# A change to a kernel

A Trainium2 kernel in Tile for eight cores. Each change is traced through the code before it is run; then its result is given, and at the end why.

## The inputs

From the reference program:

~~~python
kernel_name = 'mk_prb_d1_jaxref_r4_0938ef'
~~~

The reference program's inputs, by name, type and shape, before any split over the cores:

~~~text
L0_attn_x: bfloat16 [2, 4096, 256]
L0_attn_norm_w: bfloat16 [256]
L0_attn_in_proj_w: bfloat16 [1024, 256]
L0_attn_conv_w: bfloat16 [512, 1, 4]
L0_attn_conv_b: bfloat16 [512]
L0_attn_x_proj_w: bfloat16 [48, 512]
L0_attn_dt_proj_w: bfloat16 [512, 16]
L0_attn_dt_proj_b: bfloat16 [512]
L0_attn_A_log: bfloat16 [512, 16]
L0_attn_D_param: bfloat16 [512]
L0_attn_out_proj_w: bfloat16 [256, 512]
L0_ffn_gate_w: bfloat16 [8, 256]
L0_ffn_w1: bfloat16 [8, 512, 256]
L0_ffn_w2: bfloat16 [8, 256, 512]
L0_ffn_w3: bfloat16 [8, 512, 256]
~~~

## The kernel

This version passes the check below. Lines that stand in the diff are not repeated here, as marked.

~~~python
import contextlib
import numpy as np
import concourse.bass as bass
from concourse import mybir
G8 = [list(range(8))]
F32 = mybir.dt.float32
BF = mybir.dt.bfloat16
AL = mybir.AluOpType
AF = mybir.ActivationFunctionType
ET = mybir.EngineType
PSUM = bass.MemoryType.PSUM
DRAM = bass.MemoryType.DRAM
NCH = 4
K = 512
# ... lines 15 to 21 stand in the diff
    return {
        "L0_attn_conv_w": (q, None, None),
        "L0_attn_conv_b": (q,),
        "L0_attn_x_proj_w": (None, q),
        "L0_attn_dt_proj_w": (q, None),
        "L0_attn_dt_proj_b": (q,),
        "L0_attn_A_log": (q, None),
        "L0_attn_D_param": (q,),
        "L0_ffn_w1": (e, None, None),
        "L0_ffn_w2": (e, None, None),
        "L0_ffn_w3": (e, None, None),
    }
def kernel(tc, ins, outs):
    nc = tc.nc
    out = outs[0]
    I = {k.replace("L0_attn_", "").replace("L0_ffn_", ""): v for k, v in ins.items()}
    V, S, P, T = nc.vector, nc.scalar, nc.gpsimd, nc.tensor
    es = contextlib.ExitStack()
    with es:
        es.enter_context(tc.manual_schedule(engines={ET.PE, ET.Activation, ET.DVE, ET.Pool}))
        def pool(name, bufs, **kw):
            return es.enter_context(tc.tile_pool(name=name, bufs=bufs, **kw))
        cp = pool("const", 1)
        w1p = pool("work1", 1)
        wk = pool("work", 2)
        dram = pool("dram", 1, space=DRAM)
        psG = pool("psG", 3, space=PSUM)
        psB = pool("psB", 2, space=PSUM)
        psY = pool("psY", 1, space=PSUM)
        setup_stack = contextlib.ExitStack()
        sp = setup_stack.enter_context(tc.tile_pool(name="setup", bufs=1))
        def pg(shape, dt=F32):
            return psG.tile(shape, dt, name="pg", tag="pg")
        pid = nc.sync.partition_id()
        bt, qt = pid // 4, pid % 4
        bpe = T.partition_id() // 4
        def allgather(pairs):
            with tc.collective(replica_groups=G8, shared_outs=[p[0] for p in pairs], sems=1) as cc:
                (recv,) = cc.sems
                inc = 0
# ... lines 62 to 109 stand in the diff
        r1 = cp.tile([128, NCH, 2], F32, name="r1")
        E1, E2 = 1e-5, float(np.finfo(np.float32).eps)
        xst = {}
        xgs = {}
        def stats(c0, c1):
            for c in range(c0, c1):
                for b in range(2):
                    st = wk.tile([128, 6], F32, name="bst")
                    V.bn_stats(st[:], xo[:, c, b, :])
                    V.bn_aggr(mv[:, c, b, :], st[:])
            sl = slice(c0, c1)
            V.tensor_scalar(ssc[:, sl], mv[:, sl, :, 1], 1.0 + E2, E1 * E2, AL.mult, AL.add)
            V.tensor_scalar(r1[:, sl], mv[:, sl, :, 1], E1, None, AL.add)
            S.activation(ssc[:, sl], ssc[:, sl], AF.Sqrt)
            S.activation(r1[:, sl], r1[:, sl], AF.Sqrt)
            V.reciprocal(ssc[:, sl], ssc[:, sl])
            V.reciprocal(r1[:, sl], r1[:, sl])
        def xs_prep(c):
            xs = sp.tile([128, 2, 256], BF, name="xs")
            for b in range(2):
                V.tensor_scalar(xs[:, b, :], xo[:, c, b, :], mv[:, c, b, 0:1], ssc[:, c, b:b + 1], AL.subtract, AL.mult)
            ps = pg([128, 4, 128], BF)
            for b in range(2):
                for h in range(2):
                    T.transpose(ps[:, b * 2 + h, :], xs[:, b, h * 128:(h + 1) * 128], identb[:])
            t = cp.tile([128, 8, 64], BF, name=f"xst{c}")
            V.tensor_copy(t[:].rearrange("p (x a) k -> p x a k", a=2), ps[:].rearrange("p x (k a) -> p x a k", a=2))
            xst[c] = t
        def xs_gather(c):
            if c > 0:
                tail = w1p.tile([128, 8, 2], BF, name="tail")
                V.tensor_copy(tail[:], xgs[c - 1][:, :, K:K + 2])
            xg = w1p.tile([128, 8, 2 + K], BF, name="xg")
            if c == 0:
                V.memset(xg[:, :, 0:2], 0.0)
            else:
# ... lines 146 to 191 stand in the diff
            v = xgs[c][:].rearrange("p (b y) k -> p b y k", b=2)
# ... lines 193 to 199 stand in the diff
                for dlt in range(4):
                    s_, off = TAPS[a][dlt]
                    for h in range(2):
# ... lines 203 to 213 stand in the diff
            pat = "R p f -> S (R p) f"
            allgather([(g[i][:], sv[16 * i:16 * i + 16, :], pat, "repeat") for i in range(3)])
            D[c]["g"] = g
        def pre_z(c):
            sz = wk.tile([128, 2, K], BF, name="sz")
            for a in range(2):
                ps = pg([128, K])
                for h in range(2):
# ... lines 222 to 270 stand in the diff
            for s in range(SG):
# ... lines 272 to 312 stand in the diff
            if g == 0:
                d["y"] = [psY.tile([128, K], F32, name=f"y{a}") for a in range(2)]
                for a in range(2):
# ... lines 316 to 336 stand in the diff
            fin = w1p.tile([128, 2, 256], BF, name="fin")
            ps = pg([128, 2, 256])
# ... lines 339 to 348 stand in the diff
            d = D.setdefault(("m", c), {})
            dwb = w1p.tile([128, 8, 256], BF, name="dwb")
            nc.sync.dma_start(out=dwb[:], in_=dwd[:, c * 256:(c + 1) * 256].unsqueeze(0).broadcast_to([128, 8, 256]))
            d["dwb"] = dwb
            d["ym"] = psY.tile([128, 2, 256], F32, name="ym")
        def moe_y(c, e):
            d = D[("m", c)]
            for m in range(2):
# ... lines 357 to 374 stand in the diff
                        col = wo_ + h * 512 + i * 128
# ... lines 376 to 485 stand in the diff
            for h in range(2):
                T.transpose(ps[:, h * 128:(h + 1) * 128], wo[:, h, q * 128:(q + 1) * 128], identb[:])
            V.tensor_copy(woT[:, q, :], ps[:])
        for c in range(2, NCH):
# ... lines 490 to 533 stand in the diff
~~~

## The check

Each version is built for the chip and then run in the instruction-level simulator with its race detector on. The run must end, and the outputs must be finite and agree with the reference within bounds. A version can fail by a data race, a semaphore race, a deadlock, NaN or inf, wrong values, a read of memory that it has not written, or a refusal by the build. The simulator fills memory that was never written with NaN and refuses most reads of bytes that still belong to an earlier tile. Tile gives a tile its slot at its first write; tiles of one tag take their slots in the order in which the code first writes them, while other ready work may be reordered; a deadlock over slots is found when the kernel is built. The race detector takes semaphore waits and drains, with what follows from them, as order. Queue order serves between TensorE's matmuls and transposes, except in the row-tile case below; on another engine it does not order a compute instruction's write after an earlier compute instruction's read, whatever the distance. It also counts as data races, when nothing orders them, two engines on one PSUM bank and 32-partition quadrant, reads included; two matmuls from different row tiles of one tiling mode into one bank and quadrant; and two Pool instructions in which different Q7 cores both read or both write the same 16 partitions, the cores being counted from each operand's start partition. A wait on an engine's compute instruction covers its earlier compute instructions. Most reads of SBUF or PSUM bytes last written under another tensor's name are refused, padding included.

## Change 1, to the kernel above

~~~diff
--- before.py
+++ after.py
@@ -15,7 +15,6 @@
 SG = 2
 NG = 16 // SG
 LOOK = 4
-BURST = 2
 def input_shard_spec():
     q = ("core_b", "hbm")
     e = ("core_a", "core_b", "hbm")
@@ -62,48 +61,58 @@
                 for o, i, pat, kind in pairs:
                     inc += cc.remote_dma_broadcast_einops(o, i, remote_sem=recv, **{kind: pat})
                 cc.wait_inc(recv, inc, acquire=[p[0] for p in pairs])
-        xo = cp.tile([128, NCH, 2, 256], BF, name="xo")
-        xsrc = I["x"].rearrange("b (c r p) d -> p r c b d", c=NCH, r=8)
-        for c in range(NCH):
-            nc.sync.dma_start(out=xo[:, c], in_=xsrc[:, bass.ds(pid, 1), c].rearrange("p o b d -> p (o b) d"))
         p_ = np.arange(128)
         msk = np.stack([(p_ // 64 == b).astype(np.float32) for b in range(2)])
         cst = np.concatenate([np.eye(128), (p_[:, None] % 16 == np.arange(16)[None, :])], axis=1).astype(np.float32)
         cstT = nc.inline_tensor(cst, name="cstT")
         mskT = nc.inline_tensor(msk, name="mskT")
+        xo = cp.tile([128, NCH, 2, 256], BF, name="xo")
+        xsrc = I["x"].rearrange("b (c r p) d -> p r c b d", c=NCH, r=8)
+        def ldx(c):
+            nc.sync.dma_start(out=xo[:, c], in_=xsrc[:, bass.ds(pid, 1), c].rearrange("p o b d -> p (o b) d"))
+        def load(shape, src, name, eng):
+            t = sp.tile(shape, BF, name=name)
+            eng.dma_start(out=t[:], in_=src)
+            return t
+        ldx(0)
         cstf = cp.tile([128, 144], F32, name="cstf")
         S.dma_start(out=cstf[:], in_=cstT[:])
         identf, self_ = cstf[:, 0:128], cstf[:, 128:144]
+        warm = cp.tile([1, 1], F32, name="warm")
+        V.memset(warm[:], 1.0)
+        S.activation(warm[:], warm[:], AF.Sqrt)
         wx = sp.tile([128, 2, 256], BF, name="wx")
         nc.sync.dma_start(out=wx[:, 0, :], in_=I["in_proj_w"][bass.ds(qt * 128, 128), :])
         nc.sync.dma_start(out=wx[:, 1, :], in_=I["in_proj_w"][bass.ds(qt * 128 + 512, 128), :])
-        mask = cp.tile([128, 1], F32, name="mask")
-        nc.sync.dma_start(out=mask[:], in_=mskT[bass.ds(bt, 1), :].rearrange("o p -> p o"))
-        def load(shape, src, name):
-            t = sp.tile(shape, BF, name=name)
-            S.dma_start(out=t[:], in_=src)
-            return t
+        convw_ = load([128, 4], I["conv_w"].rearrange("p o j -> p (o j)"), "convw_", S)
+        normw_ = load([128, 2], I["norm_w"].rearrange("(h p) -> p h", p=128), "normw_", S)
+        w1 = sp.tile([128, 4, 256], BF, name="w1")
+        w3 = sp.tile([128, 4, 256], BF, name="w3")
+        w2 = sp.tile([128, 2, 512], BF, name="w2")
+        wo = sp.tile([128, 2, 512], BF, name="wo")
+        nc.sync.dma_start(out=w1[:], in_=I["w1"].rearrange("o (i p) d -> p (o i) d", p=128))
+        for c in range(1, NCH):
+            ldx(c)
+        def late_loads():
+            r = {}
+            r["convb"] = load([128, 1], I["conv_b"].rearrange("(p o) -> p o", o=1), "convb_", S)
+            r["xpw"] = load([48, 128], I["x_proj_w"][:, :], "xpw", S)
+            r["dtw"] = load([128, 16], I["dt_proj_w"][:, :], "dtw", S)
+            r["gw"] = load([8, 256], I["gate_w"][:, :], "gw_", S)
+            S.dma_start(out=w3[:], in_=I["w3"].rearrange("o (i p) d -> p (o i) d", p=128))
+            nc.sync.dma_start(out=w2[:], in_=I["w2"].rearrange("o (h p) i -> p (o h) i", p=128))
+            mask = cp.tile([128, 1], F32, name="mask")
+            nc.sync.dma_start(out=mask[:], in_=mskT[bass.ds(bt, 1), :].rearrange("o p -> p o"))
+            r["mask"] = mask
+            r["dtb"] = load([128, 1], I["dt_proj_b"].rearrange("(p o) -> p o", o=1), "dtb_", nc.sync)
+            r["alog"] = load([128, 16], I["A_log"][:, :], "alog_", nc.sync)
+            r["dvec"] = load([128, 1], I["D_param"].rearrange("(p o) -> p o", o=1), "dvec_", nc.sync)
+            nc.sync.dma_start(out=wo[:], in_=I["out_proj_w"].rearrange("(h p) i -> p h i", p=128))
+            return r
         def tof32(t, shape, name):
             t2 = cp.tile(shape, F32, name=name)
             V.tensor_copy(t2[:], t[:])
             return t2
-        convw_ = load([128, 4], I["conv_w"].rearrange("p o j -> p (o j)"), "convw_")
-        convb_ = load([128, 1], I["conv_b"].rearrange("(p o) -> p o", o=1), "convb_")
-        normw_ = load([128, 2], I["norm_w"].rearrange("(h p) -> p h", p=128), "normw_")
-        xpw = load([48, 128], I["x_proj_w"][:, :], "xpw")
-        dtw = load([128, 16], I["dt_proj_w"][:, :], "dtw")
-        dtb_ = load([128, 1], I["dt_proj_b"].rearrange("(p o) -> p o", o=1), "dtb_")
-        alog_ = load([128, 16], I["A_log"][:, :], "alog_")
-        dvec_ = load([128, 1], I["D_param"].rearrange("(p o) -> p o", o=1), "dvec_")
-        gw_ = load([8, 256], I["gate_w"][:, :], "gw_")
-        w1 = sp.tile([128, 4, 256], BF, name="w1")
-        w3 = sp.tile([128, 4, 256], BF, name="w3")
-        w2 = sp.tile([128, 2, 512], BF, name="w2")
-        wo = sp.tile([128, 2, 512], BF, name="wo")
-        S.dma_start(out=w1[:], in_=I["w1"].rearrange("o (i p) d -> p (o i) d", p=128))
-        S.dma_start(out=w3[:], in_=I["w3"].rearrange("o (i p) d -> p (o i) d", p=128))
-        S.dma_start(out=w2[:], in_=I["w2"].rearrange("o (h p) i -> p (o h) i", p=128))
-        S.dma_start(out=wo[:], in_=I["out_proj_w"].rearrange("(h p) i -> p h i", p=128))
         identb = cp.tile([128, 128], BF, name="identb")
         mv = cp.tile([128, NCH, 2, 2], F32, name="mv")
         ssc = cp.tile([128, NCH, 2], F32, name="ssc")
@@ -146,46 +155,75 @@
                 V.tensor_copy(xg[:, :, 0:2], tail[:])
             allgather([(xg[:, :, 2:2 + K].rearrange("p x (r k) -> p x r k", r=8), xst[c][:], "R p x k -> S p x R k", "repeat")])
             xgs[c] = xg
+        V.tensor_copy(identb[:], identf)
         stats(0, 1)
-        V.tensor_copy(identb[:], identf)
+        L = late_loads()
+        mask = L["mask"]
         xs_prep(0)
         xs_gather(0)
         convw = tof32(convw_, [128, 4], "convw")
-        convb = tof32(convb_, [128, 1], "convb")
         normw = tof32(normw_, [128, 2], "normw")
         wxf = sp.tile([128, 5, 256], F32, name="wxf")
         for dlt in range(4):
             V.tensor_scalar(wxf[:, dlt, :], wx[:, 0, :], convw[:, 3 - dlt:4 - dlt], None, AL.mult)
-        V.tensor_copy(wxf[:, 4, :], wx[:, 1, :])
+        P.tensor_copy(wxf[:, 4, :], wx[:, 1, :])
         wT = cp.tile([128, 2, 5, 128], BF, name="wT")
-        for h in range(2):
-            for lo, hi in ((0, 4), (4, 5)):
+        for lo, hi in ((0, 4), (4, 5)):
+            for h in range(2):
                 ps = pg([128, 4, 128])
                 for k in range(lo, hi):
                     T.transpose(ps[:, k - lo, :], wxf[:, k, h * 128:(h + 1) * 128], identf)
                 V.tensor_scalar(wT[:, h, lo:hi, :], ps[:, :hi - lo, :], normw[:, h:h + 1], None, AL.mult)
         xpT = cp.tile([128, 48], BF, name="xpT")
         ps = pg([128, 48], BF)
-        T.transpose(ps[:], xpw[:], identb[:48, :48])
+        T.transpose(ps[:], L["xpw"][:], identb[:48, :48])
         V.tensor_copy(xpT[:], ps[:])
-        dtr = sp.tile([128, 8, 16], BF, name="dtr")
-        V.tensor_copy(dtr[:], dtw[:, None, :].broadcast_to([128, 8, 16]))
+        convb = tof32(L["convb"], [128, 1], "convb")
+        stats(1, NCH)
+        wst = sp.tile([128, 3072], BF, name="wst")
+        def wst13(n):
+            wsrc = (w1, w3)[n]
+            for h in range(2):
+                ps = pg([128, 512], BF)
+                for i in range(4):
+                    T.transpose(ps[:, i * 128:(i + 1) * 128], wsrc[:, i, h * 128:(h + 1) * 128], identb[:])
+                V.tensor_copy(wst[:, n * 1024 + h * 512:n * 1024 + (h + 1) * 512], ps[:])
+        def wst2():
+            for i2 in range(2):
+                ps = pg([128, 512], BF)
+                for i1 in range(2):
+                    i = i2 * 2 + i1
+                    for h in range(2):
+                        T.transpose(ps[:, i1 * 256 + h * 128:i1 * 256 + (h + 1) * 128], w2[:, h, i * 128:(i + 1) * 128], identb[:])
+                V.tensor_copy(wst[:, 2048 + i2 * 512:2048 + (i2 + 1) * 512], ps[:])
+        wall = cp.tile([128, 8, 3072], BF, name="wall")
+        def wall_gather(k3):
+            allgather([(wall[:, :, k3 * 1024:(k3 + 1) * 1024], wst[:, k3 * 1024:(k3 + 1) * 1024], "R p f -> S p R f", "repeat")])
+        wst13(0)
+        wall_gather(0)
+        def late_weights():
+            dtr = sp.tile([128, 8, 16], BF, name="dtr")
+            V.tensor_copy(dtr[:], L["dtw"][:, None, :].broadcast_to([128, 8, 16]))
+            ps = pg([128, 128], BF)
+            T.transpose(ps[:], dtr[:].rearrange("p a b -> p (a b)"), identb[:])
+            V.tensor_scalar(dtsel[:], ps[:], mask[:], None, AL.mult)
+            V.memset(bsel[:], 0.0)
+            V.tensor_scalar(bsel[:, 0, 0:16], self_, mask[:], None, AL.mult)
+            V.tensor_scalar(bsel[:, 1, 32:48], self_, mask[:], None, AL.mult)
+            V.tensor_copy(dtb[:], L["dtb"][:])
+            V.tensor_copy(dvec[:], L["dvec"][:])
+            V.tensor_scalar(diagD[:], identf, dvec[:], None, AL.mult)
+            V.memset(ones16[:], 1.0)
+            V.memset(carry[:], 0.0)
+            V.tensor_copy(alog[:], L["alog"][:])
         dtsel = cp.tile([128, 128], BF, name="dtsel")
-        ps = pg([128, 128], BF)
-        T.transpose(ps[:], dtr[:].rearrange("p a b -> p (a b)"), identb[:])
-        V.tensor_scalar(dtsel[:], ps[:], mask[:], None, AL.mult)
-        bsel = cp.tile([128, 16], BF, name="bsel")
-        V.tensor_scalar(bsel[:], self_, mask[:], None, AL.mult)
-        dtb = tof32(dtb_, [128, 1], "dtb")
-        dvec = tof32(dvec_, [128, 1], "dvec")
+        bsel = cp.tile([128, 2, 48], BF, name="bsel")
+        dtb = cp.tile([128, 1], F32, name="dtb")
+        dvec = cp.tile([128, 1], F32, name="dvec")
         diagD = cp.tile([128, 128], BF, name="diagD")
-        V.tensor_scalar(diagD[:], identf, dvec[:], None, AL.mult)
         ones16 = cp.tile([16, 128], BF, name="ones16")
-        V.memset(ones16[:], 1.0)
         carry = cp.tile([128, 16], BF, name="carry")
-        V.memset(carry[:], 0.0)
-        alog = tof32(alog_, [128, 16], "alog")
-        stats(1, NCH)
+        alog = cp.tile([128, 16], F32, name="alog")
         D = {}
         TAPS = [[(0, 0), (1, -1), (0, -1), (1, -2)], [(1, 0), (0, 0), (1, -1), (0, -1)]]
         def xrhs(c, h, a, off):
@@ -193,7 +231,7 @@
             return v[:, bass.ds(bpe, 1), h * 2 + a, 2 + off:2 + off + K].rearrange("p o k -> p (o k)")
         def pre_u(c):
             u = wk.tile([128, 2, K], BF, name="u")
-            stage = w1p.tile([48, 2, K], BF, name="stage")
+            D[c] = dict(u=u)
             for a in range(2):
                 ps = pg([128, K])
                 n = 0
@@ -203,11 +241,16 @@
                         T.matmul(ps[:], wT[:, h, dlt, :], xrhs(c, h, s_, off), start=(n == 0), stop=(n == 7))
                         n += 1
                 S.activation(u[:, a, :], ps[:], AF.Silu, bias=convb[:])
+        def pre_x(c):
+            stage = w1p.tile([48, 2, K], BF, name="stage")
             for a in range(2):
                 ps = pg([48, K])
-                T.matmul(ps[:], xpT[:], u[:, a, :], start=True, stop=True)
-                V.tensor_copy(stage[:, a, :], ps[:])
-            D[c] = dict(u=u, stage=stage)
+                T.matmul(ps[:], xpT[:], D[c]["u"][:, a, :], start=True, stop=True)
+                if a == 0:
+                    V.tensor_copy(stage[:, a, :], ps[:])
+                else:
+                    S.copy(stage[:, a, :], ps[:])
+            D[c]["stage"] = stage
         def pre_g(c):
             sv = D[c]["stage"][:].rearrange("p a k -> p (a k)")
             g = [w1p.tile([128, 2 * K], BF, name=n) for n in ("dtg", "Bg", "Cg")]
@@ -222,49 +265,57 @@
                     T.matmul(ps[:], wT[:, h, 4, :], xrhs(c, h, a, 0), start=(h == 0), stop=(h == 1))
                 S.activation(sz[:, a, :], ps[:], AF.Silu)
             D[c]["sz"] = sz
-        def pre_d(c):
+        def pre_dt(c):
             d = D[c]
-            dtg, Bg, Cg = d["g"]
-            bs = w1p.tile([16, 2, K], BF, name="bs")
-            cs = w1p.tile([16, 2, K], BF, name="cs")
-            scr = dram.tile([2, 16, 2 * K], BF, name=f"scr{c}")
-            for i, (src, dst) in enumerate(((Bg, bs), (Cg, cs))):
-                for a in range(2):
-                    ps = pg([16, K])
-                    T.matmul(ps[:], bsel[:], src[:, a * K:(a + 1) * K], start=True, stop=True)
-                    V.tensor_copy(dst[:, a, :], ps[:])
-                nc.sync.dma_start(out=scr[i], in_=dst[:].rearrange("p a k -> p (a k)"))
             delta = wk.tile([128, 2, K], F32, name="delta")
             for a in range(2):
                 ps = pg([128, K])
-                T.matmul(ps[:], dtsel[:], dtg[:, a * K:(a + 1) * K], start=True, stop=True)
+                T.matmul(ps[:], dtsel[:], d["g"][0][:, a * K:(a + 1) * K], start=True, stop=True)
                 S.activation(delta[:, a, :], ps[:], AF.Softplus, bias=dtb[:])
             d01 = wk.tile([128, K], F32, name="d01")
             P.tensor_tensor(d01[:], delta[:, 0, :], delta[:, 1, :], AL.add)
+            d.update(delta=delta, d01=d01)
+        def pre_bc(c):
+            d = D[c]
+            sb = w1p.tile([48, 2, K], BF, name="sb")
+            scr = dram.tile([2, 16, 2 * K], BF, name=f"scr{c}")
+            for a in range(2):
+                ps = pg([48, K])
+                for i in range(2):
+                    T.matmul(ps[:], bsel[:, i, :], d["g"][1 + i][:, a * K:(a + 1) * K], start=(i == 0), stop=(i == 1))
+                V.tensor_copy(sb[:, a, :], ps[:])
+            for i in range(2):
+                nc.sync.dma_start(out=scr[i], in_=sb[32 * i:32 * i + 16].rearrange("p a k -> p (a k)"))
+            d.update(sb=sb, scr=scr)
+        def pre_w(c):
+            d = D[c]
             w = wk.tile([128, 2, K], BF, name="w")
-            V.tensor_tensor(w[:], delta[:], d["u"][:], AL.mult)
+            V.tensor_tensor(w[:], d["delta"][:], d["u"][:], AL.mult)
             bc = w1p.tile([16, K], BF, name="bc")
-            V.tensor_tensor(bc[:], bs[:, 0, :], cs[:, 0, :], AL.mult)
+            V.tensor_tensor(bc[:], d["sb"][0:16, 0, :], d["sb"][32:48, 0, :], AL.mult)
             ps = pg([128, K])
             T.matmul(ps[:], ones16[:], bc[:], start=True, stop=True)
             t1 = wk.tile([128, K], BF, name="t1")
             V.tensor_tensor(t1[:], ps[:], w[:, 0, :], AL.mult)
-            d.update(scr=scr, delta=delta, d01=d01, w=w, t1=t1)
+            d.update(w=w, t1=t1)
         R = {}
-        def ld(G):
-            c, g = divmod(G, NG)
-            r = R.setdefault(G, {})
-            for i, n in enumerate(("Bb", "Cb")):
-                t = wk.tile([128, SG, 2, K], BF, name=n)
-                nc.sync.dma_start(
-                    out=t[:].rearrange("p s a k -> p (s a k)"),
-                    in_=D[c]["scr"][i, g * SG:(g + 1) * SG, :].rearrange("s t -> (s t)").unsqueeze(0).broadcast_to([128, SG * 2 * K]))
-                r[n] = t
-        def stA(G):
-            if G >= NCH * NG or "a01" in R.get(G, {}):
+        def ld(G, i):
+            if G >= NT or D.get(G // NG, {}).get("scr") is None or (i, G) in R:
                 return
             c, g = divmod(G, NG)
-            r = R.setdefault(G, {})
+            t = wk.tile([128, SG, 2, K], BF, name=("Bb", "Cb")[i])
+            nc.sync.dma_start(
+                out=t[:].rearrange("p s a k -> p (s a k)"),
+                in_=D[c]["scr"][i, g * SG:(g + 1) * SG, :].rearrange("s t -> (s t)").unsqueeze(0).broadcast_to([128, SG * 2 * K]))
+            R[(i, G)] = t
+        nextA = [0]
+        def fillA(G, n):
+            while n and nextA[0] < NT and nextA[0] <= G + LOOK and "d01" in D.get(nextA[0] // NG, {}):
+                stA(nextA[0])
+                nextA[0] += 1
+                n -= 1
+        def stA(G):
+            c, g = divmod(G, NG)
             d = D[c]
             a01 = wl.tile([128, SG, 2, K], BF, name="a01")
             ap = wl.tile([128, SG, K], F32, name="ap")
@@ -272,41 +323,42 @@
                 sc = negA[:, g * SG + s:g * SG + s + 1]
                 S.activation(a01[:, s, :, :], d["delta"][:], AF.Exp, scale=sc)
                 S.activation(ap[:, s, :], d["d01"][:], AF.Exp, scale=sc)
-            r.update(a01=a01, ap=ap)
+            R[G] = dict(a01=a01, ap=ap)
         def stB(G):
-            if G >= NCH * NG:
-                return
             c, g = divmod(G, NG)
-            ld(G)
+            ld(G, 0)
             r = R[G]
-            d = D[c]
             b = w1p.tile([128, SG, 2, K], BF, name="b")
-            V.tensor_tensor(b[:], d["w"][:, None, :, :].broadcast_to([128, SG, 2, K]), r["Bb"][:], AL.mult)
+            V.tensor_tensor(b[:], D[c]["w"][:, None, :, :].broadcast_to([128, SG, 2, K]), R[(0, G)][:], AL.mult)
             pp = w1p.tile([128, SG, K], BF, name="pp")
             V.tensor_tensor(pp[:], r["a01"][:, :, 1, :], b[:, :, 0, :], AL.mult)
-            r["pb"] = []
-            for s in range(SG):
-                pb = psB.tile([128, K], F32, name="pb")
-                T.matmul(pb[:], identb[:], b[:, s, 1, :], start=True, stop=False)
-                T.matmul(pb[:], identb[:], pp[:, s, :], start=False, stop=True)
-                r["pb"].append(pb)
-        def stC(G):
-            c, g = divmod(G, NG)
+            r.update(b=b, pp=pp, pb=[])
+        def stBp(G, s):
+            r = R[G]
+            pb = psB.tile([128, K], F32, name="pb")
+            T.matmul(pb[:], identb[:], r["b"][:, s, 1, :], start=True, stop=False)
+            T.matmul(pb[:], identb[:], r["pp"][:, s, :], start=False, stop=True)
+            r["pb"].append(pb)
+        def stC(G, s):
+            g = G % NG
             r = R[G]
             s0 = g * SG
-            H = wk.tile([128, SG, 2 + K], BF, name="H")
-            P.tensor_copy(H[:, :, 1], carry[:, s0:s0 + SG])
-            for s in range(SG):
-                V.tensor_tensor_scan(H[:, s, 2:2 + K], r["ap"][:, s, :], r["pb"][s][:], carry[:, s0 + s:s0 + s + 1], AL.mult, AL.add)
+            if s == 0:
+                r["H"] = wk.tile([128, SG, 2 + K], BF, name="H")
+                P.tensor_copy(r["H"][:, :, 1], carry[:, s0:s0 + SG])
+            V.tensor_tensor_scan(r["H"][:, s, 2:2 + K], r["ap"][:, s, :], r["pb"][s][:], carry[:, s0 + s:s0 + s + 1], AL.mult, AL.add)
+        def stD(G):
+            g = G % NG
+            r = R[G]
+            H = r["H"]
+            s0 = g * SG
             g5 = wk.tile([128, SG, K], BF, name="g5")
             P.tensor_tensor(g5[:], r["a01"][:, :, 0, :], H[:, :, 1:1 + K], AL.mult)
             P.tensor_copy(carry[:, s0:s0 + SG], H[:, :, 1 + K])
             q1 = wk.tile([128, SG, K], BF, name="q1")
-            P.tensor_tensor(q1[:], H[:, :, 2:2 + K], r["Cb"][:, :, 1, :], AL.mult)
+            P.tensor_tensor(q1[:], H[:, :, 2:2 + K], R[(1, G)][:, :, 1, :], AL.mult)
             r.update(g5=g5, q1=q1)
         def stE(G):
-            if G < 0:
-                return
             c, g = divmod(G, NG)
             r = R[G]
             d = D[c]
@@ -316,21 +368,21 @@
                     T.matmul(d["y"][a][:], diagD[:], d["u"][:, a, :], start=True, stop=False)
                 T.matmul(d["y"][0][:], identb[:], d["t1"][:], start=False, stop=False)
             q0 = wk.tile([128, SG, K], BF, name="q0")
-            V.tensor_tensor(q0[:], r["g5"][:], r["Cb"][:, :, 0, :], AL.mult)
-            for a, q in ((0, q0), (1, r["q1"])):
+            V.tensor_tensor(q0[:], r["g5"][:], R[(1, G)][:, :, 0, :], AL.mult)
+            for a, q in ((1, r["q1"]), (0, q0)):
                 for s in range(SG):
                     T.matmul(d["y"][a][:], identb[:], q[:, s, :], start=False, stop=(g == NG - 1 and s == SG - 1))
-            if g == NG - 1:
-                finish(c)
         def finish(c):
             d = D[c]
             ys = w1p.tile([128, 8, 64, 2], BF, name="ys")
-            for a in range(2):
+            for a in (1, 0):
                 V.tensor_tensor(ys[:, :, :, a], d["y"][a][:].rearrange("p (r k) -> p r k", r=8),
                                 d["sz"][:, a, :].rearrange("p (r k) -> p r k", r=8), AL.mult)
+            d["ys"] = ys
+        def finish_x(c):
             yr = w1p.tile([128, 8, 128], BF, name="yr")
-            allgather([(yr[:], ys[:].rearrange("p r k a -> p r (k a)"), "R p S f -> S p R f", "rearrange")])
-            d["yr"] = yr
+            allgather([(yr[:], D[c]["ys"][:].rearrange("p r k a -> p r (k a)"), "R p S f -> S p R f", "rearrange")])
+            D[c]["yr"] = yr
         def finish2(c):
             d = D[c]
             yr = d["yr"]
@@ -339,10 +391,12 @@
             for b in range(2):
                 for q in range(4):
                     T.matmul(ps[:, b, :], yr[:, 4 * b + q, :], woT[:, q, :], start=(q == 0), stop=(q == 3))
-            V.tensor_tensor(fin[:], ps[:], d["fb"][:], AL.add)
+            V.tensor_tensor(fin[:], ps[:], D[("fb", c)][:], AL.add)
             fa = dram.tile([8, 128, 512], BF, name=f"fa{c}")
             allgather([(fa[:].rearrange("r p f -> p r f"), fin[:].rearrange("p b d -> p (b d)"), "R p f -> S p R f", "repeat")])
-            fav = fa[:].rearrange("r p (b d) -> (r p) b d", b=2)
+            d["fa"] = fa
+        def store(c):
+            fav = D[c]["fa"][:].rearrange("r p (b d) -> (r p) b d", b=2)
             for b in range(2):
                 nc.sync.dma_start(out=out[b, c * 1024:(c + 1) * 1024, :], in_=fav[:, b, :])
         def moe_begin(c):
@@ -357,18 +411,23 @@
                 for i in range(4):
                     T.matmul(d["ym"][:, m, :], d["act"][e][:, i, m * 128:(m + 1) * 128], wall[:, e, 2048 + i * 256:2048 + (i + 1) * 256],
                              start=(e == 0 and m == 0 and i == 0), stop=(e == 7 and m == 1 and i == 3), skip_group_check=True)
-        def moe_unit(c, n):
+        def moe_x3(c, e):
+            d = D[("m", c)]
+            x3 = wk.tile([128, 2, 256], BF, name="x3")
+            P.tensor_tensor(x3[:], xTb[:, :, c * 256:(c + 1) * 256], d["dwb"][:, e, :].unsqueeze(1).broadcast_to([128, 2, 256]), AL.mult)
+            d[("x3", e)] = x3
+        def moe_h(n_):
+            c, n = divmod(n_, 16)
+            if n == 0:
+                moe_begin(c)
+                moe_x3(c, 0)
             d = D[("m", c)]
             e, i2 = divmod(n, 2)
-            xt = xTb[:, :, c * 256:(c + 1) * 256]
             if i2 == 0:
-                x3 = wk.tile([128, 2, 256], BF, name="x3")
-                V.tensor_tensor(x3[:], xt, d["dwb"][:, e, :].unsqueeze(1).broadcast_to([128, 2, 256]), AL.mult)
-                d["x3"] = x3
                 d.setdefault("act", {})[e] = wk.tile([128, 4, 256], BF, name="act")
             ps1 = pg([128, 2, 256])
             ps3 = pg([128, 2, 256])
-            for ps, wo_, xx in ((ps1, 0, xt), (ps3, 1024, d["x3"][:])):
+            for ps, wo_, xx in ((ps1, 0, xTb[:, :, c * 256:(c + 1) * 256]), (ps3, 1024, d[("x3", e)][:])):
                 for ii in range(2):
                     i = i2 * 2 + ii
                     for h in range(2):
@@ -376,110 +435,141 @@
                         T.matmul(ps[:, ii, :], wall[:, e, col:col + 128], xx[:, h, :], start=(h == 0), stop=(h == 1))
             sl = wk.tile([128, 2, 256], BF, name="sl")
             S.activation(sl[:], ps1[:], AF.Silu)
-            V.tensor_tensor(d["act"][e][:, i2 * 2:i2 * 2 + 2, :], ps3[:], sl[:], AL.mult)
-            if n % 2 == 0 and n > 0:
-                moe_y(c, e - 1)
-        def moe_end(c):
+            h3 = None
+            if n % 2 == 1:
+                h3 = wk.tile([128, 2, 256], BF, name="h3")
+                S.copy(h3[:], ps3[:])
+            d[("u", n)] = (sl, h3, ps3)
+            if i2 == 1 and e < 7:
+                moe_x3(c, e + 1)
+        def moe_m(n_):
+            c, n = divmod(n_, 16)
             d = D[("m", c)]
-            moe_y(c, 7)
-            fb = w1p.tile([128, 2, 256], F32, name="fb")
-            for b in range(2):
-                V.tensor_scalar(fb[:, b, :], xo[:, c, b, :], mv[:, c, b, 0:1], r1[:, c, b:b + 1], AL.subtract, AL.mult)
-            V.tensor_tensor(fb[:], fb[:], xo[:, c], AL.add)
-            V.tensor_tensor(fb[:], fb[:], d["ym"][:], AL.add)
-            D[c]["fb"] = fb
-        pre_u(0)
-        pre_g(0)
-        pre_z(0)
+            e, i2 = divmod(n, 2)
+            sl, h3, ps3 = d[("u", n)]
+            V.tensor_tensor(d["act"][e][:, i2 * 2:i2 * 2 + 2, :], (h3 if h3 is not None else ps3)[:], sl[:], AL.mult)
+        def moe_o(n_):
+            c, n = divmod(n_, 16)
+            if n % 2 == 1:
+                moe_y(c, n // 2)
+            if n == 15:
+                d = D[("m", c)]
+                fb = w1p.tile([128, 2, 256], F32, name="fb")
+                for b in range(2):
+                    P.tensor_scalar(fb[:, b, :], xo[:, c, b, :], mv[:, c, b, 0:1], r1[:, c, b:b + 1], AL.subtract, AL.mult)
+                P.tensor_tensor(fb[:], fb[:], xo[:, c], AL.add)
+                V.tensor_tensor(fb[:], fb[:], d["ym"][:], AL.add)
+                D[("fb", c)] = fb
+        cur = {"h": 0, "m": 0, "o": 0}
+        def units_h(k):
+            for _ in range(k):
+                if cur["h"] < 16 * NCH:
+                    moe_h(cur["h"])
+                    cur["h"] += 1
+        def units_m(lag):
+            while cur["m"] < cur["h"] - lag:
+                moe_m(cur["m"])
+                cur["m"] += 1
+        def units_o(lag):
+            while cur["o"] < cur["m"] - lag:
+                moe_o(cur["o"])
+                cur["o"] += 1
+        NT = NCH * NG
+        gT = sp.tile([128, 2, 8], F32, name="gT")
         gw = sp.tile([8, 256], F32, name="gw")
-        V.tensor_copy(gw[:], gw_[:])
-        gT = sp.tile([128, 2, 8], F32, name="gT")
+        V.tensor_copy(gw[:], L["gw"][:])
         ps = pg([128, 2, 8])
         for h in range(2):
             T.transpose(ps[:, h, :], gw[:, h * 128:(h + 1) * 128], identf[:8, :8])
         V.tensor_copy(gT[:], ps[:])
-        wst = sp.tile([128, 3072], BF, name="wst")
-        for n, wsrc in ((0, w1), (1, w3)):
-            for h in range(2):
-                ps = pg([128, 512], BF)
-                for i in range(4):
-                    T.transpose(ps[:, i * 128:(i + 1) * 128], wsrc[:, i, h * 128:(h + 1) * 128], identb[:])
-                V.tensor_copy(wst[:, n * 1024 + h * 512:n * 1024 + (h + 1) * 512], ps[:])
-        for i2 in range(2):
-            ps = pg([128, 512], BF)
-            for i1 in range(2):
-                i = i2 * 2 + i1
-                for h in range(2):
-                    T.transpose(ps[:, i1 * 256 + h * 128:i1 * 256 + (h + 1) * 128], w2[:, h, i * 128:(i + 1) * 128], identb[:])
-            V.tensor_copy(wst[:, 2048 + i2 * 512:2048 + (i2 + 1) * 512], ps[:])
-        wall = cp.tile([128, 8, 3072], BF, name="wall")
-        negA = cp.tile([128, 16], F32, name="negA")
-        pre_d(0)
-        S.activation(negA[:], alog[:], AF.Exp)
-        V.tensor_scalar(negA[:], negA[:], -1.0, None, AL.mult)
+        xnf = {}
+        for m in range(8):
+            c, b = divmod(m, 2)
+            xnf[m] = sp.tile([128, 256], F32, name=f"xnf{m % 4}")
+            if m < 4:
+                P.tensor_scalar(xnf[m][:], xo[:, c, b, :], mv[:, c, b, 0:1], r1[:, c, b:b + 1], AL.subtract, AL.mult)
+        wst13(1)
+        wst2()
+        pre_u(0)
+        pre_x(0)
+        pre_g(0)
+        pre_z(0)
         xs_prep(1)
-        xs_gather(1)
-        for k3 in range(3):
-            allgather([(wall[:, :, k3 * 1024:(k3 + 1) * 1024], wst[:, k3 * 1024:(k3 + 1) * 1024], "R p f -> S p R f", "repeat")])
+        late_weights()
         xTb = cp.tile([128, 2, 1024], BF, name="xTb")
         lg = cp.tile([128, 8, 8], F32, name="lg")
         for m in range(8):
             c, b = divmod(m, 2)
-            xnf = sp.tile([128, 256], F32, name="xnf")
-            V.tensor_scalar(xnf[:], xo[:, c, b, :], mv[:, c, b, 0:1], r1[:, c, b:b + 1], AL.subtract, AL.mult)
+            if m >= 4:
+                P.tensor_scalar(xnf[m][:], xo[:, c, b, :], mv[:, c, b, 0:1], r1[:, c, b:b + 1], AL.subtract, AL.mult)
             ps = pg([128, 2, 128])
             for h in range(2):
-                T.transpose(ps[:, h, :], xnf[:, h * 128:(h + 1) * 128], identf)
-            xTf = sp.tile([128, 2, 128], F32, name="xTf")
-            V.tensor_copy(xTf[:], ps[:])
-            V.tensor_copy(xTb[:, :, m * 128:(m + 1) * 128], xTf[:])
+                T.transpose(ps[:, h, :], xnf[m][:, h * 128:(h + 1) * 128], identf)
+            xTf = wk.tile([128, 2, 128], F32, name="h3")
+            S.copy(xTf[:], ps[:])
+            V.tensor_copy(xTb[:, :, m * 128:(m + 1) * 128], ps[:])
             ps = pg([128, 8])
             for h in range(2):
                 T.matmul(ps[:], xTf[:, h, :], gT[:, h, :], start=(h == 0), stop=(h == 1))
             V.tensor_copy(lg[:, m, :], ps[:])
-        t8 = sp.tile([128, 8, 8], F32, name="t8")
-        for m in range(8):
-            V.max(t8[:, m, :], lg[:, m, :])
-        ab = sp.tile([128, 8, 8], F32, name="ab")
-        V.tensor_scalar(ab[:], lg[:], -1.0, None, AL.mult)
-        V.tensor_tensor(ab[:], ab[:], lg[:], AL.max)
-        eq1 = sp.tile([128, 8, 8], F32, name="eq1")
-        dw = sp.tile([128, 8, 8], F32, name="dw")
-        for k in range(2):
-            tk = t8[:, :, k:k + 1].broadcast_to([128, 8, 8])
-            df = sp.tile([128, 8, 8], F32, name=f"df{k}")
-            fm = sp.tile([128, 8, 8], F32, name=f"fm{k}")
-            ex = sp.tile([128, 8, 8], F32, name=f"ex{k}")
-            sm = sp.tile([128, 8], F32, name=f"sm{k}")
-            V.tensor_tensor(df[:], lg[:], tk, AL.subtract)
-            V.tensor_tensor(fm[:], ab[:], tk, AL.max)
-            V.tensor_scalar(fm[:], fm[:], -0.02, None, AL.mult)
-            V.tensor_tensor(fm[:], df[:], fm[:], AL.is_ge)
-            if k == 1:
-                ne = sp.tile([128, 8, 8], F32, name="ne")
-                V.tensor_scalar(ne[:], eq1[:], -1.0, 1.0, AL.mult, AL.add)
-                V.tensor_tensor(fm[:], fm[:], ne[:], AL.mult)
-                V.tensor_scalar(df[:], df[:], 0.0, None, AL.min)
-            S.activation(ex[:], df[:], AF.Exp)
-            V.tensor_tensor(ex[:], ex[:], fm[:], AL.mult)
-            V.reduce_sum(sm[:], ex[:], axis=mybir.AxisListType.X)
-            V.reciprocal(sm[:], sm[:])
-            eq = eq1 if k == 0 else sp.tile([128, 8, 8], F32, name="eq2")
-            V.tensor_tensor(eq[:], lg[:], tk, AL.is_equal)
-            sb = sm[:].unsqueeze(2).broadcast_to([128, 8, 8])
-            if k == 0:
-                V.tensor_tensor(dw[:], eq[:], sb, AL.mult)
-            else:
-                V.tensor_tensor(ex[:], eq[:], sb, AL.mult)
-                V.tensor_tensor(dw[:], dw[:], ex[:], AL.add)
-        dwT = sp.tile([8, 1024], BF, name="dwT")
-        for m4 in range(2):
-            ps = pg([8, 512])
-            for m in range(4):
-                T.transpose(ps[:, m * 128:(m + 1) * 128], dw[:, m4 * 4 + m, :], identf)
-            V.tensor_copy(dwT[:, m4 * 512:(m4 + 1) * 512], ps[:])
-        dwd = dram.tile([8, 1024], BF, name="dwd")
-        nc.sync.dma_start(out=dwd[:], in_=dwT[:])
+        pre_dt(0)
+        negA = cp.tile([128, 16], F32, name="negA")
+        S.activation(negA[:], alog[:], AF.Exp)
+        pre_bc(0)
+        V.tensor_scalar(negA[:], negA[:], -1.0, None, AL.mult)
+        ld(0, 0)
+        ld(0, 1)
+        xs_gather(1)
+        pre_w(0)
+        ld(1, 0)
+        wall_gather(1)
+        wall_gather(2)
+        def router():
+            t8 = sp.tile([128, 8, 8], F32, name="t8")
+            for m in range(8):
+                V.max(t8[:, m, :], lg[:, m, :])
+            ab = sp.tile([128, 8, 8], F32, name="ab")
+            V.tensor_scalar(ab[:], lg[:], -1.0, None, AL.mult)
+            V.tensor_tensor(ab[:], ab[:], lg[:], AL.max)
+            eq1 = sp.tile([128, 8, 8], F32, name="eq1")
+            dw = sp.tile([128, 8, 8], F32, name="dw")
+            for k in range(2):
+                tk = t8[:, :, k:k + 1].broadcast_to([128, 8, 8])
+                df = sp.tile([128, 8, 8], F32, name=f"df{k}")
+                fm = sp.tile([128, 8, 8], F32, name=f"fm{k}")
+                ex = sp.tile([128, 8, 8], F32, name=f"ex{k}")
+                sm = sp.tile([128, 8], F32, name=f"sm{k}")
+                V.tensor_tensor(df[:], lg[:], tk, AL.subtract)
+                V.tensor_tensor(fm[:], ab[:], tk, AL.max)
+                V.tensor_scalar(fm[:], fm[:], -0.02, None, AL.mult)
+                V.tensor_tensor(fm[:], df[:], fm[:], AL.is_ge)
+                if k == 1:
+                    ne = sp.tile([128, 8, 8], F32, name="ne")
+                    V.tensor_scalar(ne[:], eq1[:], -1.0, 1.0, AL.mult, AL.add)
+                    V.tensor_tensor(fm[:], fm[:], ne[:], AL.mult)
+                    V.tensor_scalar(df[:], df[:], 0.0, None, AL.min)
+                S.activation(ex[:], df[:], AF.Exp)
+                V.tensor_tensor(ex[:], ex[:], fm[:], AL.mult)
+                V.reduce_sum(sm[:], ex[:], axis=mybir.AxisListType.X)
+                V.reciprocal(sm[:], sm[:])
+                eq = eq1 if k == 0 else sp.tile([128, 8, 8], F32, name="eq2")
+                V.tensor_tensor(eq[:], lg[:], tk, AL.is_equal)
+                sb = sm[:].unsqueeze(2).broadcast_to([128, 8, 8])
+                if k == 0:
+                    V.tensor_tensor(dw[:], eq[:], sb, AL.mult)
+                else:
+                    V.tensor_tensor(ex[:], eq[:], sb, AL.mult)
+                    V.tensor_tensor(dw[:], dw[:], ex[:], AL.add)
+            dwT = sp.tile([8, 1024], BF, name="dwT")
+            for m4 in range(2):
+                ps = pg([8, 512])
+                for m in range(4):
+                    T.transpose(ps[:, m * 128:(m + 1) * 128], dw[:, m4 * 4 + m, :], identf)
+                V.tensor_copy(dwT[:, m4 * 512:(m4 + 1) * 512], ps[:])
+            dwd = dram.tile([8, 1024], BF, name="dwd")
+            nc.sync.dma_start(out=dwd[:], in_=dwT[:])
+            return dwd
+        dwd = router()
         woT = cp.tile([128, 4, 256], BF, name="woT")
         for q in range(4):
             ps = pg([128, 256], BF)
@@ -490,44 +580,64 @@
             xs_prep(c)
         setup_stack.close()
         wl = pool("look", LOOK, reuse_waits="tile")
-        NT = NCH * NG
-        stA(0)
-        stA(1)
+        UN = [[0, 0, 3, 0, 4, 4, 3, 0], [3, 3, 2, 0, 3, 4, 3, 0], [2, 3, 2, 0, 3, 4, 2, 0], [3, 3, 2, 0, 3, 3, 2, 0]]
+        AN = [2, 2, 2, 2, 0, 0, 2, 2]
+        fillA(-1, 2)
         stB(0)
-        def step(G, look=2):
+        stBp(0, 0)
+        stBp(0, 1)
+        for G in range(NT):
             c, g = divmod(G, NG)
-            if look:
-                if (G + look) // NG == c or (G + look) // NG in D and "delta" in D[(G + look) // NG]:
-                    stA(G + look)
-            stB(G + 1)
-            stC(G)
-            stE(G - 1)
-            if g == 1 and c > 0:
+            nx = c + 1 < NCH
+            k = UN[c][g]
+            ld(G + 2, 0)
+            ld(G + 1, 1)
+            if g == 0 and nx:
+                pre_u(c + 1)
+            if G + 1 < NT:
+                stB(G + 1)
+            k1 = (k + 1) // 2
+            units_h(k1)
+            stC(G, 0)
+            units_m(2)
+            if G + 1 < NT:
+                stBp(G + 1, 0)
+            units_h(k - k1)
+            units_m(2)
+            stC(G, 1)
+            stD(G)
+            if G + 1 < NT:
+                stBp(G + 1, 1)
+            units_o(1)
+            if g == 1 and nx:
+                pre_g(c + 1)
+            if g == 2 and nx:
+                pre_z(c + 1)
+                pre_dt(c + 1)
+            if G > 0:
+                stE(G - 1)
+            if g == 0 and nx:
+                pre_x(c + 1)
+            if g == 0 and c > 0:
+                finish(c - 1)
+                finish_x(c - 1)
+            units_m(1 if k else 0)
+            if AN[g] and (c or g >= 3 or True):
+                fillA(G, AN[g])
+            if not k:
+                units_o(0)
+            if g == 2 and nx:
+                pre_bc(c + 1)
+            if g == 3 and nx:
+                pre_w(c + 1)
+            if g == 3 and c > 0:
                 finish2(c - 1)
-        for c in range(NCH):
-            for g in range(NG):
-                G = c * NG + g
-                if g == BURST:
-                    for L in range(2, LOOK):
-                        stA(G + L - 1)
-                    if c + 1 < NCH:
-                        pre_u(c + 1)
-                        pre_g(c + 1)
-                        pre_z(c + 1)
-                    moe_begin(c)
-                    for n in range(6):
-                        moe_unit(c, n)
-                    step(G, 0)
-                elif g == BURST + 1:
-                    for n in range(6, 16):
-                        moe_unit(c, n)
-                    moe_end(c)
-                    if c + 1 < NCH:
-                        pre_d(c + 1)
-                    if c + 2 < NCH:
-                        xs_gather(c + 2)
-                    step(G, 2)
-                else:
-                    step(G, 2)
+            if g == 5 and c > 0:
+                store(c - 1)
+            if g == 4 and c + 2 < NCH:
+                xs_gather(c + 2)
         stE(NT - 1)
+        finish(NCH - 1)
+        finish_x(NCH - 1)
         finish2(NCH - 1)
+        store(NCH - 1)
~~~

### Trace

1. Hunks in diff order.
 - `BURST` is dropped.
 - Loads: x chunks go through `ldx`. Small loads are split between the S and sync queues, with `late_loads` returning a dict `L`. `warm` [1,1] is new.
 - Weight preparation: `wst13`, `wst2`, `wall_gather`, `late_weights`. `bsel` becomes [128,2,48].
 - `pre_u` is split into `pre_u`/`pre_x`. `pre_d` is split into `pre_dt`/`pre_bc`/`pre_w`; `sb` [48,2,K] replaces `bs` and `cs`.
 - `ld(G, i)`, `fillA` with `nextA`, `stB`/`stBp`, `stC(G, s)`/`stD`/`stE`: pools `wl` (4 slots), `psB` (2 banks), `wk` (2 slots).
 - `finish`, `finish_x`, `finish2` and `store` are separated.
 - `moe_unit` is split into `moe_h`, `moe_m`, `moe_o`: tags `x3`, `sl`, `h3`, `act` (`wk`, 2 slots) and `pg` (3 banks).
 - The main loop is rewritten with `UN`, `AN` and the lags.

2. Loads. `L = late_loads()` precedes every `L[...]` read, and `mask = L["mask"]` precedes `late_weights()`. `w3` is written there before `wst13(1)`, and `w2` before `wst2()`. `identb` is copied before `xs_prep(0)`. `bsel`, `dtb`, `carry` and `alog` are filled by `late_weights()`, called before `pre_dt(0)` and `S.activation(negA[:], alog[:], AF.Exp)`. Each name has a writer first, so this closes.

3. `sb` bytes. Is any row of `sb` unwritten? `V.memset(bsel[:], 0.0)` and the two selector writes make all 48 stationary columns defined. The matmul writes 48 rows, and `V.tensor_copy(sb[:, a, :], ps[:])` copies them all. The data is good. However, `V.tensor_tensor(bc[:], d["sb"][0:16, 0, :], d["sb"][32:48, 0, :], AL.mult)` has two SBUF inputs starting at partitions 0 and 32. The Trainium skill's VectorE page says the compiler back end compares those starts and refuses such a `tensor_tensor`, and that the pair can hang with a later exposed instruction. Tile inserts waits for the hang. Whether this check's build runs the refusing pass is not printed, so H stays possible.

4. `fillA` against `wl` (4 slots). `fillA(-1, 2)` makes groups 0 and 1. G=0 makes 2, 3; G=1 makes 4, 5; G=2 makes 6 (bound 6); G=3 makes 7; G=4, 5 make none; G=6 makes 8, 9 if `d01` of chunk 1 exists, which `pre_dt(1)` gave at G=2. `stB(G + 1)` always finds `R[G + 1]`. Group G+4 is written after `stD(G)`, the last reader of `a01` of G. At the last trip, `nextA[0] < NT` stops the loop. Closed.

5. `pb` slots. Entering G, `pb(G,0)` and `pb(G,1)` fill both banks. `stC(G, 0)` frees one for `stBp(G + 1, 0)`, and `stC(G, 1)` frees the other for `stBp(G + 1, 1)`. So PE cannot pass `stBp(G + 1, 1)` until DVE has run `stC(G, 1)`. This is sound if nothing ahead of `stC(G, 1)` on DVE needs PE work queued behind `stBp(G + 1, 1)`.

6. Does anything? The DVE order within a trip is `stB(G + 1)`, `stC(G, 0)`, `units_m(2)`, `units_m(2)`, `stC(G, 1)`. The PE order is `units_h(k1)`, `stBp(G + 1, 0)`, `units_h(k - k1)`, `stBp(G + 1, 1)`, then `units_o(1)` with `moe_y`. `moe_m` writes `act`, a `wk` tag of 2 slots, whose last reader is `moe_y` in `moe_o`. The counters must be walked.

7. Chunk 0 counters (h, m, o), with `UN[0] = [0, 0, 3, 0, 4, 4, 3, 0]`.
 - G=2, k=3, k1=2: h=2, m=0; h=3, m=1; `units_o(1)` leaves o=0; `units_m(1)` gives m=2.
 - G=3, k=0: `units_o(1)` gives o=1; `units_m(0)` gives m=3; `units_o(0)` gives o=3. `moe_o(1)` issued `moe_y(0, 0)`.
 - G=4, k=4: h=5, m stays 3; h=7, m=5 (`moe_m(3)`, `moe_m(4)`). Unit 4 first writes `act(2)`; `act(0)` was already released by `moe_y(0, 0)`. `units_o(1)` runs `moe_o(3)`, which is `moe_y(0, 1)`, so o=4. `units_m(1)` runs `moe_m(5)`, m=6.
 - G=5, k=4: h=9, `moe_m(6)` first writes `act(3)` in the slot of `act(1)`, whose reader `moe_y(0, 1)` is issued. m=7. Then h=11, and `units_m(2)` runs `moe_m(7)` and `moe_m(8)`, with o still 4.

8. Unit 8 is e=4, i2=0: it is the first write of `act(4)`. The live `act` tiles are `act(2)` and `act(3)`. `act(2)` is released by `moe_y(0, 2)`, issued by `moe_o(5)`, and o=4 says that has not been issued. It comes in the `units_o(1)` of G=5, after `stBp(6, 1)` on PE.
 - The tile was named in `moe_h(8)`, but its slot is taken at `V.tensor_tensor(d["act"][e][...` in `moe_m(8)`, so the claim falls exactly here.
 - The cycle: `moe_m(8)` on DVE waits for `moe_y(0, 2)` on PE. That stands behind `stBp(6, 1)` on PE. That waits for the bank of `pb(5,1)`, freed by `stC(5, 1)`. That stands behind `moe_m(8)` on DVE.

9. Can reordering break the ring? `tc.manual_schedule(engines={ET.PE, ET.Activation, ET.DVE, ET.Pool})` names both PE and DVE, so on its face both keep the written order. If other ready work could move, `stC(5, 1)` ahead of `moe_m(8)` would dissolve it. The body of `manual_schedule` is not printed. The replaced code avoided the shape: `moe_unit` issued `moe_y(c, e - 1)` right after the first `act(e)` write, so only two `act` tiles were ever needed.

10. `sl` and `pg`, same window. `sl(9)` waits for `moe_m(7)` and `sl(10)` for `moe_m(8)`; those precede nothing they depend on. `ps3` of even units is held until `moe_m`: units 6 and 8 hold two banks and the third serves the rest, since `S.copy(h3[:], ps3[:])` frees odd units early. These close by themselves.

11. Chunk buffers. `u(c+1)` at g=0 takes the slot of `u(c-1)`, last read by `stE` at that chunk's g=0 and `pre_w`. `sz(c+1)` at g=2 follows `finish(c - 1)` at g=0. `stage` is written at g=0 and gathered at g=1. `fb(0)` is read by `finish2(0)` at G=11; `fb(1)` comes with unit 31 at G=14. The `UN` rows sum to 14, 18, 16 and 16, that is 64 = 16·`NCH`. No fault.

12. Weighing. The slot ring in step 8 is fixed by the counters at G=5 and is found while the schedule is formed, before any back-end operand check on the quadrant pair of step 3. The forecast is a deadlock over the `act` slot against the `pb` bank. The refusal is second, and a pass requires DVE or PE to leave written order.

Verdict before the run: it deadlocks (chance of passing: 27 in 100).

### Result

The version deadlocked.

~~~text
concourse.bass_interp.DeadlockException: Deadlock detected!
Tile dwb_1376 (needed by I-1377, InstDMACopy from kernel.py::405) is waiting for a slot of tag 'dwb' (without tag= or offset=, a tile's tag is its name) of pool 'work1' (bufs=1); all of that tag's slots are held by dwb_788.
Tile Cb_1054 (needed by I-1055, InstDMACopy from kernel.py::307) is waiting for a slot of tag 'Cb' (without tag= or offset=, a tile's tag is its name) of pool 'work' (bufs=2); all of that tag's slots are held by Cb_896, Cb_948.
Tile Bb_1256 (needed by I-1257, InstDMACopy from kernel.py::307) is waiting for a slot of tag 'Bb' (without tag= or offset=, a tile's tag is its name) of pool 'work' (bufs=2); all of that tag's slots are held by Bb_1052, Bb_1159.
Tile act_1076 (needed by I-1126, InstTensorTensor from kernel.py::450) is waiting for a slot of tag 'act' (without tag= or offset=, a tile's tag is its name) of pool 'work' (bufs=2); all of that tag's slots are held by act_1005, act_970.
Tile sl_1123 (needed by I-1124, InstActivation from kernel.py::437) is waiting for a slot of tag 'sl' (without tag= or offset=, a tile's tag is its name) of pool 'work' (bufs=2); all of that tag's slots are held by sl_1087, sl_1106.
Tile pb_1133 (needed by I-1134, InstMatmult from kernel.py::339) is waiting for a slot of tag 'pb' (without tag= or offset=, a tile's tag is its name) of pool 'psB' (bufs=2); all of that tag's slots are held by pb_1026, pb_1093.
If the tiles on a line above must be live at the same time, raise bufs= for their tag or give some of them another tag.
Core 0, ins I-1127, InstTensorScalarPtr from kernel.py::349 deadlocked waiting for instruction I-1126, InstTensorTensor from kernel.py::450 to start in instruction I-1127
Core 0, ins I-1129, InstTensorTensor from kernel.py::356 deadlocked waiting for instruction I-1127, InstTensorScalarPtr from kernel.py::349 to complete in instruction I-1129
[cut]
~~~

## Trying a fix

Step 8 found it: `act_1076`, needed by I-1126 (`moe_m(8)`), finds `act_970` and `act_1005` held; I-1127, `stC(5, 1)`, stands behind it, and `pb_1133` finds `pb_1026` and `pb_1093` held. A repair must put `moe_y(0, 2)` on PE ahead of `stBp(6, 1)`.

~~~diff
--- before.py
+++ after.py
@@ -603,4 +603,5 @@
             if G + 1 < NT:
                 stBp(G + 1, 0)
+            units_o(1)
             units_h(k - k1)
             units_m(2)
~~~

At G=5 the added call sees m=7 and issues `moe_o(5)`, hence `moe_y(0, 2)`, before `stBp(6, 1)`. In every trip, each even `moe_m(j)` then follows `moe_o(j - 3)`, across chunks too. No slot or byte is added. The new risk is the `fb` addition, now possibly ahead of `stC(G, 1)`; its PE and Pool inputs stand earlier. The quadrant pair in `bc`, or a race that the deadlock hid, may still fail. Chance of passing: 77 in 100.

The patched version passed the check.

The run confirms that the added `units_o(1)` clears the deadlock and that no second fault follows in the check; the patched version was not run on a chip. It cures the fault, keeping every split. It gives up a little freedom: due `moe_y` calls now precede the second `units_h`. "A repair must put `moe_y(0, 2)`" is too strong: by the counters a third `act` slot would serve too, if it fits in SBUF.

## Why change 1 failed

The rule is Tile's: a tile takes its slot at its first write, here the `V.tensor_tensor` into `d["act"][e]`, and the written order on VectorE and TensorE holds while it waits. Before the change, `moe_unit` issued `moe_y(c, e - 1)` right after the first write of each `act` tile, and `moe_end` the last one, so two slots were enough and no later scan had to free a bank first.

On a chip. The build stops while the instructions are being ordered, so no program exists and nothing reaches a chip.

The trace in hindsight. Steps 7 and 8 decided it, and their counters hold. Step 9's open question about `manual_schedule` is settled by the scan waiting for `moe_m(8)` to start.

Step 11 is false in "`fb(1)` comes with unit 31 at G=14". There `moe_h` has issued unit 31 and h is 32, but m stops at 31; `moe_o(31)`, which writes `fb(1)`, falls at G=15. Nothing turned on it.

Step 3's refusal doubt: the patched version keeps the product of `d["sb"][0:16, 0, :]` and `d["sb"][32:48, 0, :]` and passed, so this check does not refuse it. The skill's page says that the compiler back end does, and no run shows that pass.

To carry over. When a consumer is moved later than its producer by a lag, count for each rotating tag the tiles first written before the consumer that frees the oldest is issued. Where they are more than the slots, check whether that consumer stands, on its engine, behind an instruction that waits for work standing behind the blocked first write on the producer's engine.
